# A change to a kernel

A Trainium2 kernel in raw Bass. Each change is traced through the code before it is run; then its result is given, and at the end why.

## The inputs

From the reference program:

~~~python
kernel_name = 'mk_hybrid_d2_jaxref_r8_fc8d51'
~~~

The reference program's inputs, by name, type and shape:

~~~text
L0_attn_a_x: float32 [1, 2048, 128]
L0_attn_a_W_DQ: float32 [128, 32]
L0_attn_a_W_UQ: float32 [32, 128]
L0_attn_a_W_QR: float32 [32, 64]
L0_attn_a_W_DKV: float32 [128, 32]
L0_attn_a_W_UK: float32 [32, 128]
L0_attn_a_W_UV: float32 [32, 128]
L0_attn_a_W_KR: float32 [128, 4]
L0_attn_a_W_O: float32 [128, 128]
L0_attn_b_W_write: float32 [128, 128]
L0_attn_b_W_read: float32 [128, 128]
L0_attn_b_decay: float32 []
L0_attn_b_log_alpha: float32 []
L0_ffn_index_b: int32 [256]
L0_ffn_index_t: int32 [256]
L0_ffn_sw1: float32 [64, 128]
L0_ffn_sb1: float32 [64]
L0_ffn_sw2: float32 [64, 128]
L0_ffn_sb2: float32 [64]
L0_ffn_sw3: float32 [128, 64]
L0_ffn_sb3: float32 [128]
L0_ffn_s_ln_g: float32 [64]
L0_ffn_s_ln_b: float32 [64]
L0_ffn_sg_w: float32 [1, 128]
L0_ffn_sg_b: float32 [1]
L0_ffn_eg_w: float32 [8, 128]
L0_ffn_eg_b: float32 [8]
L0_ffn_exp_bias: float32 [8]
L0_ffn_ew1: float32 [8, 64, 128]
L0_ffn_eb1: float32 [8, 64]
L0_ffn_ew2: float32 [8, 64, 128]
L0_ffn_eb2: float32 [8, 64]
L0_ffn_ew3: float32 [8, 128, 64]
L0_ffn_eb3: float32 [8, 128]
L0_ffn_sel_ln_g: float32 [64]
L0_ffn_sel_ln_b: float32 [64]
L1_attn_a_Wq: float32 [1024, 128]
L1_attn_a_Wk: float32 [1024, 128]
L1_attn_a_Wv: float32 [1024, 128]
L1_attn_a_Wo: float32 [128, 1024]
L1_attn_a_bo: float32 [128]
L1_attn_b_W_qkv: float32 [384, 128]
L1_attn_b_W_out: float32 [128, 128]
L1_ffn_gate_w: float32 [8, 128]
L1_ffn_gate_bias: float32 [8]
L1_ffn_w1: float32 [8, 256, 128]
L1_ffn_w2: float32 [8, 128, 256]
L1_ffn_w3: float32 [8, 256, 128]
L1_ffn_sw1: float32 [256, 128]
L1_ffn_sw2: float32 [128, 256]
L1_ffn_sw3: float32 [256, 128]
~~~

## The kernel

This version passes the check below. Parts that the changes do not touch are left out, as marked.

~~~python
import itertools
from contextlib import ExitStack
import numpy as np
import concourse.bass as bass
from concourse import mybir
ACT = mybir.ActivationFunctionType
ALU = mybir.AluOpType
F32 = mybir.dt.float32
BF16 = mybir.dt.bfloat16
I32 = mybir.dt.int32
F32R = mybir.dt.float32r
AX = mybir.AxisListType
P = 128
S = 2048
T = S // P
G = 4
NB = 512
SPLIT = 4
XO = 4
EPS = 1e-5
STAGES = 8
NH, DH, DR, DL = 16, 8, 4, 32
DQK = DH + DR
# ... lines 24 to 26 left out
NE, FH, M = 8, 64, 256
CD = 64
NX, GI = 9, 256
PARTS = [(0, 0), (0, 1), (1, 0)]
ROWS = [0, 12, 24]
ROWN = 36
# ... lines 33 to 35 left out
        self.tensor, self.words, self.native, self.at = tensor, words, native, 0
    def reset(self):
        self.at = 0
    def take(self, *shape, dtype=None):
        n = int(np.prod(shape))
        words = n if dtype is not BF16 else n // 2
        view = self.tensor[:, self.at:self.at + words]
        self.at += words
        assert self.at <= self.words, (self.at, self.words)
        if dtype not in (None, self.native):
            view = view.bitcast(dtype)
        if len(shape) > 1:
            names = "abcde"[:len(shape)]
            view = view.rearrange(f"p ({' '.join(names)}) -> p {' '.join(names)}",
                                  **{c: n for c, n in zip(names, shape)})
        return view
def program(nc, I, out):
    ctx = ExitStack()
    with ctx:
        def sb(name, shape, dt=F32):
            return ctx.enter_context(nc.sbuf_tensor(name, shape, dt))
        def sem(name):
            return ctx.enter_context(nc.semaphore(name))
        pair = [ctx.enter_context(nc.psum_tensor(f"pair{i}", [P, 2, NB], F32)) for i in range(4)]
        bank = [pair[i // 2][:, i % 2, :] for i in range(8)]
        x = sb("x", [P, T, P])
        xn = sb("xn", [P, T, P])
        xnT = sb("xnT", [P, XO + S])
        ident = sb("ident", [P, P])
# ... lines 65 to 72 left out
        ROUND = 4 * S + 2 * WEIGHTS
        ARENA = 46500 - ROUND
        LATER_AT = 18804
        arena = Arena(sb("arena", [P, ARENA]), ARENA)
        rounded = Arena(sb("rounded", [P, ROUND], F32R), ROUND, F32R)
        xr = rounded.take(2, S)
# ... lines 79 to 95 left out
        def xtile(t):
            return slice(XO + P * t, XO + P * (t + 1))
# ... lines 98 to 132 left out
        def ln_low_group(pool, k, g):
            if k == 7 and g < G - 1:
                pool.wait_ge(g_whi, 3 + g + 1)
            else:
                pool.wait_ge(ln_xnT, 4 * k + g + 1)
            pool.tensor_tensor(xr[:, 1, NB * g:NB * (g + 1)], xnT[:, xcol(g)],
                               xr[:, 0, NB * g:NB * (g + 1)].bitcast(F32), ALU.subtract).then_inc(ln_lo, 1)
# ... lines 140 to 159 left out
        def ln_group_scalar(act, k, g, home=None, high=True):
# ... lines 161 to 164 left out
            act.activation(xnT[:, xcol(g)], home[:, :], ACT.Copy).then_inc(ln_xnT, 1)
# ... lines 166 to 171 left out
        arena.at = T * NH * 32
# ... lines 173 to 187 left out
        arena.at = fold_words
# ... lines 189 to 193 left out
        arena.at = mla_words
# ... lines 195 to 198 left out
        arena.at = mla_words
# ... lines 200 to 275 left out
        def mla_load(sp):
            sp.wait_ge(m_zeroed, 2)
            for half in range(2):
                cols = slice(S // 2 * half, S // 2 * (half + 1))
                for rows in (slice(0, 32), slice(64, 96)):
                    sp.dma_start(cosT[rows, cols], I["cosT"][rows, cols]).then_inc(a_cos[half], 16)
                    sp.dma_start(sinT[rows, cols], I["sinT"][rows, cols]).then_inc(a_cos[half], 16)
            sp.dma_start(m_wo, I["WO"]).then_inc(a_wo2, 16)
        def mla_sync(sp):
# ... lines 285 to 292 left out
            def back(g):
# ... lines 294 to 297 left out
                for side in range(2):
                    for c in range(3):
                        for i in range(2):
                            rows = 48 * (g % 2) + DQK * i
# ... lines 302 to 313 left out
        def rope_add(pool, rows, half, b):
            cols = slice(NB * b, NB * (b + 1))
            pool.tensor_tensor(z[rows, half, cols], z[rows, half, cols], ropes[rows, b % 2], ALU.add).then_inc(a_z, 1)
        def mla_gpsimd(pool, loop_hook):
# ... lines 318 to 323 left out
            for m, (kind, n, h) in enumerate(RING):
# ... lines 325 to 329 left out
                elif kind == "scores":
# ... lines 331 to 333 left out
                    if masked[n]:
                        pool.wait_ge(a_clip, clip_to[m])
                        pool.affine_select(out=pring[:, r, :, c:c + P], in_=pring[:, r, :, c:c + P],
                                           compare_op=ALU.is_ge, fill=0.0, base=0,
                                           pattern=[[0, 2], [1, P]], channel_multiplier=-1).then_inc(a_mask, 1)
                    if h == 1:
                        loop_hook(n)
        def mla_select_gpsimd(pool):
# ... lines 342 to 345 left out
            pool.affine_select(out=low, in_=low, compare_op=ALU.is_ge, fill=0.0, base=-ROWS[1],
                               pattern=[[-64, 2], [-DQK, 2]], channel_multiplier=1).then_inc(m_zeroed, 1)
            pool.wait_ge(m_zeroed, 4)
            pool.affine_select(out=low, in_=low, compare_op=ALU.is_ge, fill=0.0, base=ROWS[1] + DQK - 1,
                               pattern=[[64, 2], [DQK, 2]], channel_multiplier=-1).then_inc(m_zeroed, 1)
# ... lines 351 to 360 left out
        def mla_fold_scalar(act):
# ... lines 362 to 365 left out
            act.activation(m_wv, bank[2][:, 0:P], ACT.Copy).then_inc(a_folded, 1)
        def mla_scalar(act):
            def value_copy(g):
                act.wait_ge(a_v, g + 1)
                act.activation(vpad[:, 4 * g:4 * g + 4, :, 0:DH],
                               bank[6 + g % 2][:, :].rearrange("p (t h d) -> p t h d", t=4, h=NH),
                               ACT.Copy).then_inc(a_vcopied, 1)
# ... lines 373 to 376 left out
            for m, (kind, n, h) in enumerate(RING):
# ... lines 378 to 383 left out
                if kind == "turned":
                    act.activation(attnT, home[m][:, 0, :], ACT.Copy).then_inc(a_exp, 1)
                elif kind == "xnT":
                    act.activation(xnT[:, xcol(h)], home[m][:, 0, :], ACT.Copy).then_inc(a_exp, 1)
                elif kind == "scores":
# ... lines 389 to 393 left out
                    act.activation(pring[:, r % 6, :, c:NB], home[m][:, :, c:NB], ACT.Exp,
                                   scale=float(1.0 / np.sqrt(np.float32(DQK)))).then_inc(a_exp, 1)
# ... lines 396 to 400 left out
                else:
# ... lines 402 to 404 left out
                    act.activation(parts[0:CP, c % 2, :, 0, :], home[m][0:CP, :, :], ACT.Copy).then_inc(a_exp, 1)
# ... lines 406 to 408 left out
            act.activation(oT[:, 0], bank[7][:, :], ACT.Copy).then_inc(a_atc, 1)
            ffn_centred_scalar(act, 1)
        def mla_vector(dve):
# ... lines 412 to 430 left out
            for b in range(G):
# ... lines 432 to 434 left out
                rope(b, pair[b % 3]).then_inc(a_rope, 1)
# ... lines 436 to 441 left out
            def norm_block(j):
# ... lines 443 to 445 left out
                dve.reciprocal(rdenA[:, :].rearrange("p (i h) -> p i h", i=4), o[:, :, :, DH]).then_inc(a_rden, 1)
# ... lines 447 to 453 left out
            for m, (kind, n, h) in enumerate(RING):
# ... lines 455 to 482 left out
                elif kind == "compact":
                    c = compacts.index((kind, n, h))
                    dve.tensor_tensor(parts[0:CP, c % 2, :, 1, :], home[m][0:CP, :, :],
                                      parts[0:CP, c % 2, :, 0, :].bitcast(F32), ALU.subtract).then_inc(a_clip, 1)
# ... lines 487 to 504 left out
        def mla_fold_tensor(pe):
            pe.wait_ge(a_w, 64)
            pe.matmul(bank[0][:, 0:2 * HR], m_dqT[0:DL, :], m_qr2[0:DL, :]).then_inc(a_fold, 1)
            pe.transpose(bank[1][:, 0:DL], m_dkvT[0:DL, :], ident[0:DL, 0:DL]).then_inc(a_fold, 1)
            pe.matmul(bank[2][:, 0:P], m_dkvT[0:DL, :], m_uv[0:DL, :]).then_inc(a_fold, 1)
        def mla_tensor(pe):
# ... lines 511 to 545 left out
            def twist(m):
                _, _, b = RING[m]
                free(m)
                pe.matmul(home[m][0:64, 0, :], m_wab[:, 2, 0:64], xnT[:, xcol(b)]).then_inc(a_scores, 1)
            def prepare(m):
# ... lines 551 to 556 left out
                for side in range(2):
                    rows = slice(64 * side, 64 * side + 64)
# ... lines 559 to 583 left out
            def scores(n):
# ... lines 585 to 590 left out
                for h in range(2):
                    m = place[("scores", n, h)]
                    free(m)
                    for i in range(2):
                        rows = slice(64 * i, 64 * i + ROWN)
# ... lines 596 to 598 left out
            def values(n):
# ... lines 600 to 607 left out
                for head in range(4):
                    r = 2 * n + head // 2
                    ins = pe.matmul(bank[6 + j % 2][32 * head:32 * head + DH + 1, c:NB], vpad[:, kt, 4 * g + head, :],
                                    pring[:, r % 6, head % 2, c:NB], start=(kt == 0), stop=(n == last_unit[(g, qb)]),
                                    tile_position=(0, 32 * head))
# ... lines 613 to 683 left out
        arena.at = resid_words
        f_i1, f_i2 = arena.take(2, M + 2), arena.take(M + 2)
        arena.at = resid_words
        f_bt = arena.take(2, NE + 1, FH, dtype=BF16)
        arena.at = resid_words
# ... lines 689 to 835 left out
        def ffn_centred_scalar(act, part):
# ... lines 837 to 840 left out
            else:
                act.wait_ge(f_fold, 3)
                act.activation(f_w3[0:FH, 4, :], bank[5][0:FH, 0:P], ACT.Copy).then_inc(f_fold, 1)
# ... lines 844 to 859 left out
        def ffn_scalar(act, rep):
            act.wait_ge(f_gath, rep + 1)
            act.activation(f_xm, bank[4][:, 0:M], ACT.Copy).then_inc(f_xmc, 1)
# ... lines 863 to 880 left out
            for m in range(2):
# ... lines 882 to 887 left out
                act.activation(f_moe[:, m, :], bank[5 + 2 * m][:, P:2 * P], ACT.Copy).then_inc(f_moc, 1)
# ... lines 889 to 891 left out
        def ffn_vector(dve, rep):
# ... lines 893 to 937 left out
            dve.tensor_tensor(sc[:, LOG], bank[5][:, 0:2 * (NE + 1)].rearrange("p (m e) -> p m e", m=2),
                              f_bg.unsqueeze(1).broadcast_to([P, 2, NE + 1]), ALU.add).then_inc(f_lg, 1)
# ... lines 940 to 992 left out
        def ffn_gather(pe, rep, g):
# ... lines 994 to 999 left out
            if rep == 0 and g == 1:
                pe.wait_ge(f_fold, 2)
                pe.matmul(bank[5][0:FH, 0:P], f_mid[0:FH, 0:FH], f_w3[0:FH, 4, :])
                for kt in range(5):
                    rows = P if kt < 4 else FH
# ... lines 1005 to 1011 left out
        def ffn_tensor(pe, rep):
# ... lines 1013 to 1051 left out
            def turn_chosen(m):
# ... lines 1053 to 1055 left out
                pe.transpose(bank[5 + 2 * m][0:FH + NE + 1, 0:P], f_z[:, m, 4 * P:], ident[:, :]).then_inc(f_zturn, 1)
            def chosen_out(m):
                pe.wait_ge(f_zc, 2 * rep + m + 1)
                for kt in range(5):
                    rows = P if kt < 4 else FH + NE + 1
# ... lines 1061 to 1089 left out
        arena.at = later_words
# ... lines 1091 to 1096 left out
        arena.at = keep_words
# ... lines 1098 to 1127 left out
        def dla_gpsimd(pool):
# ... lines 1129 to 1132 left out
            pool.iota(b_expoi[:, 2 * P + 1:2 * P + 2], [[1, 1]], base=P, channel_multiplier=0).then_inc(b_iota, 1)
            pool.wait_ge(b_iota, 3)
            pool.affine_select(out=b_pow[:, 0:P], in_=b_pow[:, 0:P], compare_op=ALU.is_ge, fill=0.0, base=-1,
                               pattern=[[1, P]], channel_multiplier=-1).then_inc(b_iota, 1)
            for g in range(G):
                pool.wait_ge(ln_xnT, 8 + g + 1)
                pool.tensor_tensor(b_xdec[:, 4 * g:4 * g + 4, :], xnT[:, xcol(g)].rearrange("p (t n) -> p t n", t=4),
                                   b_pow[:, P:2 * P].unsqueeze(1).broadcast_to([P, 4, P]), ALU.mult).then_inc(b_xd, 1)
# ... lines 1141 to 1168 left out
        def dla_vector(dve):
# ... lines 1170 to 1181 left out
            for g in range(G):
                dve.wait_ge(b_scm, g + 1)
                dve.tensor_tensor(b_sm2[:, 4 * g:4 * g + 4, :], bank[g][:, :].rearrange("p (t n) -> p t n", t=4),
                                  b_pow[:, 0:P].unsqueeze(1).broadcast_to([P, 4, P]), ALU.mult).then_inc(b_smd, 1)
# ... lines 1186 to 1198 left out
        def dla_tensor(pe):
# ... lines 1200 to 1202 left out
            for g in range(G):
                pe.wait_ge(ln_xnT, 8 + g + 1)
                for i in range(4):
                    ins = pe.matmul(bank[g][:, P * i:P * (i + 1)], xnT[:, xtile(4 * g + i)], b_wv)
# ... lines 1207 to 1209 left out
                for i in range(4):
                    ins = pe.transpose(bank[4 + g % 2][:, P * i:P * (i + 1)], xnT[:, shifted(4 * g + i)], ident[:, :])
                ins.then_inc(b_wt, 1)
            for g in range(G):
                pe.wait_ge(b_vc, g + 1)
                for i in range(4):
                    t = 4 * g + i
                    ins = pe.matmul(bank[g][:, P * i:P * (i + 1)], xnT[:, shifted(t)], xnT[:, xtile(t)])
# ... lines 1218 to 1235 left out
        arena.at = LATER_AT
# ... lines 1237 to 1241 left out
        c_wvT = arena.take(NH, CD)
        c_woT = arena.take(NH // 2, P)
        c_bo = arena.take(P)
        c_wnat_words = arena.at
        c_wnat = arena.take(2, NH // 2, P)
        rounded.at = 4 * S
        g_w = [rounded.take(NX * GI) for _ in range(3)]
# ... lines 1249 to 1255 stand in the diff
            sp.dma_start(c_wqkT, I["C_wqkT"]).then_inc(qk_load, 16)
            sp.dma_start(d_w, I["D_w"]).then_inc(later_load, 16)
            sp.dma_start(g_gw, I["G_gw"]).then_inc(later_load, 16)
            sp.dma_start(g_gb, I["G_gb"].partition_broadcast(P)).then_inc(later_load, 16)
            sp.dma_start(g_pref, I["F_pref"].partition_broadcast(P)).then_inc(later_load, 16)
            sp.wait_ge(x_ready, 16)
            sp.dma_start(c_wnat, I["C_wnat"]).then_inc(later_load, 16)
            sp.dma_start(c_bo, I["C_bo"].partition_broadcast(P)).then_inc(later_load, 16)
# ... lines 1264 to 1279 stand in the diff
        c_diag = arena.take(2 * NH)
        c_rr = arena.take(2 * NH)
        c_ch = arena.take(NH)
        c_ones = arena.take(P)
        c_mask = arena.take(P)
        c_cnt = arena.take(P)
        c_cnti = arena.take(P, dtype=I32)
# ... lines 1287 to 1298 stand in the diff
        c_kv = arena.take(NH, CD)
        c_vhT = arena.take(NH // 2, P)
        assert arena.at >= ffn_words
        c_wqkT = arena.take(2, NH * CD)
        arena.at -= 2 * NH * CD
        c_s = arena.take(NH, P)
        work_words = arena.at
        arena.at = raw_words
        g_raw = arena.take(2, NX * GI)
        arena.at = work_words
        c_wr = []
# ... lines 1310 to 1315 stand in the diff
        c_consts = sem("c_consts")
        c_qk = sem("c_qk")
        c_sqd = sem("c_sqd")
# ... lines 1319 to 1324 stand in the diff
        c_apc = sem("c_apc")
        c_whi = sem("c_whi")
        c_wlo = sem("c_wlo")
# ... lines 1328 to 1333 left out
        c_vhd = sem("c_vhd")
        c_kvm = sem("c_kvm")
        c_kvd = sem("c_kvd")
# ... lines 1337 to 1373 stand in the diff
                xg = x[:, 4 * g:4 * g + 4, :]
                ins = pool.tensor_tensor(xg, xg, c_bo.unsqueeze(1).broadcast_to([P, 4, P]), ALU.add)
# ... lines 1376 to 1387 stand in the diff
                for i in range(4):
                    hs = slice(4 * i, 4 * i + 4)
                    pool.wait_ge(c_apc, 4 * t + i + 1)
                    if t:
                        pool.wait_ge(c_dm, t)
                    pool.tensor_tensor(c_z[:, hs, :], c_a[:, hs, :],
                                       c_cum[:, P * t:P * (t + 1)].unsqueeze(1).broadcast_to([P, 4, P]), ALU.mult
                                       ).then_inc(c_zd, 1)
                if t and t % 4 == 0:
# ... lines 1397 to 1402 stand in the diff
                act.activation(c_wr[side][:, 0], c_wqkT[:, side], ACT.Copy).then_inc(c_whi, 1)
        def cla_scalar(act):
            ln_group_scalar(act, 4, 0)
            ln_group_scalar(act, 4, 1)
            for n in range(2 * T):
                if n in (2, 4):
                    ln_group_scalar(act, 4, n // 2 + 1)
                act.wait_ge(c_qk, n + 1)
                if n >= 2:
# ... lines 1412 to 1422 stand in the diff
                        act.wait_ge(c_num, 4 * t)
                        act.wait_ge(c_zd, 4 * t)
# ... lines 1425 to 1434 stand in the diff
                act.activation(c_v[:, t % 2].rearrange("p (a h) d -> p a (h d)", a=2), pair[2][:, :, :],
# ... lines 1436 to 1448 stand in the diff
                dve.tensor_tensor(c_wr[side][:, 1], c_wqkT[:, side], c_wr[side][:, 0].bitcast(F32), ALU.subtract
                                  ).then_inc(c_wlo, 1)
        def cla_vector(dve):
            c = lambda ins: link(dve, dve_done, "dve_done", ins)
            for n in range(2 * T):
                dve.wait_ge(c_sqd, n + 1)
                side, t = divmod(n, T)
                dve.tensor_reduce(c_n2[:, t, NH * side:NH * (side + 1)],
                                  c_sq[:, n % 2, :].rearrange("p (h d) -> p h d", d=CD), AX.X, ALU.add
                                  ).then_inc(c_n2d, 1)
            dve.wait_ge(c_n2d, 2 * T)
            dve.tensor_reduce(c_mx, c_n2.rearrange("p t h -> p h t"), AX.X, ALU.max).then_inc(c_norm, 1)
            dve.wait_ge(c_consts, 2)
            dve.tensor_copy(c_cnt, c_cnti)
            dve.wait_ge(c_norm, 2)
            dve.tensor_reduce(c_r[0:2 * NH, 0:1], bank[4][0:2 * NH, 0:P], AX.X, ALU.max).then_inc(c_norm, 1)
            dve.wait_ge(c_norm, 4)
            dve.tensor_scalar(c_diag[0:2 * NH, :], ident[0:2 * NH, 0:2 * NH], c_r[0:2 * NH, 1:2], None, ALU.mult
                              ).then_inc(c_norm, 1)
            dve.wait_ge(c_norm, 6)
            c(dve.tensor_copy(c_rr, bank[4][:, 128:128 + 2 * NH]))
            c(dve.tensor_tensor(c_ch, c_rr[:, 0:NH], c_rr[:, NH:2 * NH], ALU.mult))
            for n, i in enumerate(A_ORDER):
# ... lines 1472 to 1474 left out
                dve.tensor_tensor(hs, bank[i].rearrange("p (h n) -> p h n", h=4),
                                  ch.unsqueeze(2).broadcast_to([P, 4, P]), ALU.mult).then_inc(c_asd, 1)
            dve.wait_ge(ln_xnT, 20)
            def running_sum(g):
                if g:
                    dve.wait_ge(c_cumd, g)
                dve.tensor_tensor_scan(c_cum[:, NB * g:NB * (g + 1)], xnT[:, xcol(g)], c_zero[:, 0:NB],
                                       c_cum[:, NB * g - 1:NB * g] if g else 0.0, ALU.add, ALU.add).then_inc(c_cumd, 1)
# ... lines 1483 to 1492 stand in the diff
                    dve.wait_ge(c_consts, 3)
                dve.wait_ge(c_out, t + 1)
                ins = dve.tensor_tensor(x[:, t, :], bank[7][:, 0:P], x[:, t, :], ALU.add)
                ins.then_inc(x_ready if t % 4 == 3 else c_xadd, 1)
            for t in range(T):
                for i in range(4):
                    hs = slice(4 * i, 4 * i + 4)
# ... lines 1500 to 1502 left out
                    dve.tensor_tensor(c_ar[:, 1, hs, :], bank[i].rearrange("p (h n) -> p h n", h=4),
                                      c_ar[:, 0, hs, :].bitcast(F32), ALU.subtract).then_inc(c_alo, 1)
                if t:
                    outputs(t - 1)
                for i in range(4):
                    hs = slice(4 * i, 4 * i + 4)
                    dve.wait_ge(c_scm, 4 * t + i + 1)
                    dve.scalar_tensor_tensor(c_s[:, hs, :], bank[i].rearrange("p (h n) -> p h n", h=4), 1.0,
                                             c_mask.unsqueeze(1).broadcast_to([P, 4, P]), ALU.add, ALU.mult
# ... lines 1512 to 1514 left out
                else:
                    for g in range(1, G):
                        running_sum(g)
# ... lines 1518 to 1524 stand in the diff
                        ln_moment(dve, 5, g)
                    elif phase == 1:
                        ln_normalise(dve, 5, g)
                    elif phase == 3:
                        gate_steps(dve, 0, g, (0,), bank[5])
                if t in (8, 12):
# ... lines 1531 to 1539 stand in the diff
                        dve.wait_ge(c_kvm, 4 * t + i + 1)
                        own = bank[i][:, 0:4 * CD].rearrange("p (h d) -> p h d", h=4)
                        if t:
# ... lines 1543 to 1550 stand in the diff
            moe_low(dve, 0, 0)
            update(T - 1)
            ln_moment(dve, 5, G - 1)
# ... lines 1554 to 1558 left out
        def cla_tensor(pe):
# ... lines 1560 to 1562 left out
            for n in range(2 * T):
# ... lines 1564 to 1572 left out
                for a in range(2):
                    for q, (v, w) in enumerate(PARTS):
                        ins = pe.matmul(pair[(n + 2) % 3][:, a, :], xr[:, v, P * t:P * (t + 1)],
                                        c_wr[side][:, w, NB * a:NB * (a + 1)], start=(q == 0), stop=(q == 2))
                ins.then_inc(c_qk, 1)
            pe.wait_ge(c_sqd, 2 * T - 2)
            pe.wait_ge(later_load, LATER)
            for n, i in enumerate(A_ORDER):
                if n == 2:
                    pe.wait_ge(c_sqd, 2 * T)
                rows = slice(CD * (i // 2), CD * (i // 2 + 1))
                for j in range(4):
                    ins = pe.matmul(bank[i][:, P * j:P * (j + 1)], c_wnat[rows, 0, 4 * (i % 2) + j, :],
                                    c_wnat[rows, 1, 4 * (i % 2) + j, :])
                ins.then_inc(c_am, 1)
                if n == 2:
                    pe.wait_ge(c_norm, 1)
                    pe.transpose(bank[4][0:2 * NH, 0:P], c_mx, ident[:, :]).then_inc(c_norm, 1)
            pe.wait_ge(c_norm, 5)
            pe.matmul(bank[4][:, 128:128 + 2 * NH], c_ones[0:2 * NH, :], c_diag[0:2 * NH, :]).then_inc(c_norm, 1)
            ends = c_cum.rearrange("p (t n) -> p t n", n=P)[:, 0:T - 1, P - 1]
            def ends_of_chunks():
                pe.wait_ge(c_cumd, G)
                for j in range(NH // 2):
                    ins = pe.matmul(bank[5][:, T * j + 1:T * (j + 1)], c_wvT[:, 2 * j:2 * j + 2, :], ends)
                ins.then_inc(c_norm, 1)
            def project(t):
                for i in range(4):
                    if t == 0:
                        pe.wait_ge(c_asd, (3, 4, 4, 4)[i])
                    elif t < T:
                        pe.wait_ge(c_kvd, 4 * (t - 1) + i + 1)
# ... lines 1605 to 1624 stand in the diff
                    ins = pe.matmul(bank[7][:, 0:P], c_vhT[:, j, :], c_woT[:, j, :], start=(j == 0), stop=(j == NH // 2 - 1))
# ... lines 1626 to 1643 stand in the diff
                pe.wait_ge(c_vc, t + 1)
                if t >= 6 and t % 4 == 2:
                    ln_group_tensor(pe, 5, (t - 6) // 4, bank[5])
# ... lines 1647 to 1650 left out
                for j in range(NH // 2):
# ... lines 1652 to 1656 left out
                    if t:
                        for i in range(2):
                            pe.matmul(o[CD * i:CD * (i + 1), :], c_kv[:, 2 * j + i, :], c_a[:, 2 * j + i, :],
                                      start=True, stop=False, tile_position=(0, CD * i))
                    if j % 2 == 0:
                        pe.wait_ge(c_scd, 4 * t + j // 2 + 1)
                    for i in range(2):
                        ins = pe.matmul(o[CD * i:CD * (i + 1), :], c_v[:, t % 2, 2 * j + i, :], c_s[:, 2 * j + i, :],
# ... lines 1665 to 1685 stand in the diff
        g_wb0 = arena.take(NE, NB)
        g_s = arena.take(3, NB)
        g_yT = arena.take(2, NB)
        assert arena.at <= 8576
        arena.at = 8576
# ... lines 1691 to 1693 left out
        arena.at = c_wnat_words
# ... lines 1695 to 1699 left out
        rounded.at = XR_WORDS
        g_hh = rounded.take(4, 2, NB)
# ... lines 1702 to 1709 left out
        g_h1 = sem("g_h1")
        g_h3 = sem("g_h3")
        g_silu = sem("g_silu")
# ... lines 1713 to 1719 left out
        STEPS = [(b, e) for b in range(G) for e in range(NX)]
        HALVES = [(b, e, i) for b, e in STEPS for i in range(2)]
        NHALF = len(HALVES)
        ends = {b: max(m for m, h in enumerate(HALVES) if h[0] == b) for b in range(G)}
        begins = {b: min(m for m, h in enumerate(HALVES) if h[0] == b) for b in range(G)}
# ... lines 1725 to 1729 left out
        def gate_logits(pe, rep, part, home):
            pe.wait_ge(ln_xnT, 20 + 8 * rep + part + 1)
            for i in range(4):
                ins = pe.matmul(home[:, NE * i:NE * (i + 1)], xnT[:, xtile(4 * part + i)], g_gw)
            ins.then_inc(g_gate, 1)
        def gate_turn(pe, rep, part, home):
            pe.wait_ge(g_wtd, 4 * rep + part + 1)
            pe.transpose(home[0:4 * NE, 0:P], g_wt[:, part].rearrange("p e t -> p (e t)"), ident[:, :]).then_inc(g_wtt, 1)
        def gate_exponent(act, rep, part):
            ts = slice(4 * part, 4 * part + 4)
            act.wait_ge(g_gd, 4 * rep + part + 1)
            act.activation(g_lg[:, 2, ts], g_lg[:, 1, ts], ACT.Exp).then_inc(g_ge, 1)
        def gate_turned(act, rep, part, home):
            act.wait_ge(g_wtt, 4 * rep + part + 1)
            act.activation(g_wT[0:4 * NE, part, :], home[0:4 * NE, 0:P], ACT.Copy).then_inc(g_wTd, 1)
        def gate_steps(dve, rep, part, steps, home=None):
            c = lambda ins: link(dve, dve_done, "dve_done", ins)
            ts = slice(4 * part, 4 * part + 4)
            L = g_lg[:, :, ts, :]
            red = g_red[:, :, ts]
            over = lambda col: col.unsqueeze(2).broadcast_to([P, 4, NE])
            along = lambda row: row.unsqueeze(1).broadcast_to([P, 4, NE])
# ... lines 1752 to 1757 left out
            if 0 in steps:
# ... lines 1759 to 1761 left out
                dve.tensor_tensor(L[:, 1], lg, over(red[:, 0]), ALU.subtract).then_inc(g_gd, 1)
            if 1 in steps:
                dve.wait_ge(g_ge, 4 * rep + part + 1)
                c(dve.tensor_reduce(red[:, 1], L[:, 2], AX.X, ALU.add))
                c(dve.reciprocal(red[:, 2], red[:, 1]))
# ... lines 1767 to 1777 left out
        def moe_up(pe, rep, m):
# ... lines 1779 to 1783 left out
            for a in range(2):
# ... lines 1785 to 1788 left out
                for q, (w, v) in enumerate(PARTS):
                    source = (g_w, g_wlo)[w][a]
                    ins = pe.matmul(bank[mm % 2] if a == 0 else bank[2 + mm % 4],
                                    source[:, GI * e + P * i:GI * e + P * (i + 1)],
                                    xr[:, v, NB * b:NB * (b + 1)], start=(q == 0), stop=(q == 2))
# ... lines 1794 to 1800 left out
        def moe_high(act, rep, m):
# ... lines 1802 to 1805 left out
            act.activation(g_hh[:, mm % 4, 0, :], bank[2 + mm % 4], ACT.Copy).then_inc(g_hi, 1)
# ... lines 1807 to 1815 left out
        def moe_low(dve, rep, m):
            mm = NHALF * rep + m
            dve.wait_ge(g_hi, mm + 1)
            dve.tensor_tensor(g_hh[:, mm % 4, 1, :], bank[2 + mm % 4], g_hh[:, mm % 4, 0, :].bitcast(F32),
                              ALU.subtract).then_inc(g_lo, 1)
        def moe_sync(sp, rep):
# ... lines 1822 to 1824 left out
            def get(b):
                sp.wait_ge(g_wst, 16 * (4 * rep + b + 1))
                if b >= 2:
                    sp.wait_ge(g_sw, NWEIGHTED * rep + weighted[ends[b - 2]])
                elif rep == 0 and b == 0:
# ... lines 1830 to 1835 stand in the diff
                    if 4 * rep + b:
                        sp.wait_ge(g_wbl[q], 16 * (4 * rep + b))
                    src = g_wd[rep, b, 8 * q:8 * (q + 1), :].rearrange("r n -> (r n)")
# ... lines 1839 to 1843 left out
        def moe_gpsimd(pool, rep):
            for m, (b, e, i) in enumerate(HALVES):
# ... lines 1846 to 1857 left out
        def moe_scalar(act, rep):
            k = 5 + 2 * rep
            def result(b):
# ... lines 1861 to 1863 left out
                act.activation(g_yT[:, b % 2, :], bank[6 + b % 2], ACT.Copy).then_inc(g_yc, 1)
# ... lines 1865 to 1908 left out
        def moe_tensor(pe, rep):
# ... lines 1910 to 1916 left out
            def down(m):
# ... lines 1918 to 1920 left out
                if m == begins[b]:
                    if b == 0:
                        if rep == 1:
# ... lines 1924 to 1929 stand in the diff
                        pe.wait_ge(x_ready, 4 * k + b - 1)
                for q, (w, v) in enumerate(PARTS):
                    source = (g_w, g_wlo)[w][2]
                    ins = pe.matmul(bank[6 + b % 2], source[:, GI * e + P * i:GI * e + P * (i + 1)], g_hh[:, mm % 4, v, :],
                                    start=(m == begins[b] and q == 0), stop=(m == ends[b] and q == 2))
                ins.then_inc(g_dn, 1)
            def turn(b):
                pe.wait_ge(g_yc, 4 * rep + b + 1)
                for i in range(4):
                    ins = pe.transpose(bank[6 + b % 2][:, P * i:P * (i + 1)], g_yT[:, b % 2, P * i:P * (i + 1)], ident[:, :])
# ... lines 1940 to 1962 left out
        rounded.at = XR_WORDS
        d_aT = rounded.take(2, S)
        d_v = arena.take(T, P)
        d_p = arena.take(2, S)
# ... lines 1967 to 1982 left out
        SC7 = float(np.float32(1.0) / np.sqrt(np.float32(P)))
        def soft_scalar(act):
            act.wait_ge(d_fold, 1)
            act.activation(d_a, bank[0][:, 0:P], ACT.Copy)
            act.activation(d_b, bank[0][:, P:2 * P], ACT.Copy).then_inc(d_fold, 1)
            for n in range(8):
                act.wait_ge(d_pre, n + 1)
                dst = d_aT[:, 0, NB * n:NB * (n + 1)] if n < 4 else d_v[:, 4 * (n - 4):4 * (n - 3), :].rearrange("p t n -> p (t n)")
                act.activation(dst, bank[n % 4], ACT.Copy).then_inc(d_prec, 1)
            def turned(t):
                for i in range(2):
# ... lines 1994 to 1997 left out
                    act.activation(d_pT[:, i, :], bank[4 + i], ACT.Copy).then_inc(d_trA, 1)
            for t in range(T):
# ... lines 2000 to 2008 left out
                for a in range(2):
                    act.activation(d_p[:, t % 2, 2 * NB * a:2 * NB * (a + 1)].rearrange("p (a n) -> p a n", a=2),
                                   pair[a][:, :, :], ACT.Exp, bias=d_m[:, t, 3:4], scale=SC7,
# ... lines 2012 to 2014 left out
            def keep_high(g):
                act.activation(xr[:, 0, NB * g:NB * (g + 1)], xnT[:, xcol(g)], ACT.Copy).then_inc(g_whi, 1)
# ... lines 2017 to 2021 left out
        def soft_vector(dve):
# ... lines 2023 to 2043 left out
            for n in range(4):
                dve.wait_ge(d_prec, n + 1)
                dve.tensor_tensor(d_aT[:, 1, NB * n:NB * (n + 1)], bank[n],
                                  d_aT[:, 0, NB * n:NB * (n + 1)].bitcast(F32), ALU.subtract).then_inc(d_low, 1)
            for t in range(T):
                for a in range(2):
                    dve.wait_ge(d_s, 2 * t + a + 1)
                    dve.tensor_reduce(d_m[:, t, a:a + 1], pair[a][:, :, :], AX.XY, ALU.max).then_inc(d_max, 1)
# ... lines 2052 to 2177 left out
        def _(pool):
            pool.memset(cosT, 1.0).then_inc(m_zeroed, 1)
            pool.memset(ident[:, :], 0.0).then_inc(ident_done, 1)
            pool.memset(mhalf[:, :], -0.5).then_inc(ident_done, 1)
            pool.wait_ge(ident_done, 2)
            pool.affine_select(out=ident[:, :], in_=ident[:, :], compare_op=ALU.not_equal, fill=1.0, base=0,
                               pattern=[[-1, P]], channel_multiplier=1).then_inc(ident_done, 1)
# ... lines 2185 to 2289 left out
def host_layout(inputs):
# ... lines 2291 to 2339 left out
    for kt in range(4):
        for half in range(2):
            rows = slice(FH * half, FH * (half + 1))
# ... lines 2343 to 2351 left out
    for name, rows in (("F_ib", f("L0_ffn_index_b")), ("F_it", f("L0_ffn_index_t"))):
# ... lines 2353 to 2383 left out
~~~

## The check

Each version is built for the chip and then run in the instruction-level simulator with its race detector on. The run must end, and the outputs must be finite and agree with the reference within bounds. A version can fail by a data race, a semaphore race, a deadlock, NaN or inf, wrong values, a read of memory that it has not written, or a refusal by the build. The simulator fills memory that was never written with NaN and refuses most reads of bytes that still belong to an earlier tile.

## Change 1, to the kernel above

~~~diff
--- before.py
+++ after.py
@@ -1249,7 +1249,7 @@
         g_wlo = [rounded.take(NX * GI) for _ in range(3)]
         later_load = sem("later_load")
         qk_load = sem("qk_load")
-        g_stage = [sem(f"g_stage{i}") for i in range(2)]
+        g_stage = [sem(f"g_stage{i}") for i in range(3)]
         g_split = sem("g_split")
         def later_weights(sp):
             sp.wait_ge(x_ready, 4)
@@ -1264,16 +1264,16 @@
             sp.dma_start(c_wvT, I["C_wvT"]).then_inc(later_load, 16)
             sp.dma_start(c_woT, I["C_woT"]).then_inc(later_load, 16)
             for j in range(3):
-                if j == 2:
-                    sp.wait_ge(g_split, 1)
                 source = I["G_w13"][:, j].rearrange("p e h -> p (e h)") if j < 2 else I["G_w2"].rearrange("p e a n -> p (e a n)")
-                sp.dma_start(g_raw[:, j % 2, :], source).then_inc(g_stage[j % 2], 16)
+                sp.dma_start(raw_of(j), source).then_inc(g_stage[j], 16)
         LATER = 128
         arena.reset()
         c_as = arena.take(NH, P)
         c_sq = arena.take(2, NH * CD)
         arena.at -= 2 * NH * CD
         c_z = arena.take(NH, P)
+        c_vs = arena.take(NH // 2, T)
+        arena.at -= T * NH // 2
         c_n2 = arena.take(T, 2 * NH)
         c_mx = arena.take(2 * NH)
         c_r = arena.take(4)
@@ -1287,12 +1287,8 @@
         c_cum = arena.take(S)
         c_zero = arena.take(NB)
         arena.at -= NB
-        c_rep = arena.take(NH // 2, P)
-        c_den = arena.take(2, P)
-        arena.at += S - (NH // 2 + 2) * P
-        c_unit = arena.take(4, 32)
-        c_sel = arena.take(NH // 2, P)
-        c_vs = arena.take(NH // 2, T)
+        c_rep = arena.take(2, NB)
+        g_raw2 = arena.take(NX * GI)
         raw_words = arena.at
         c_v = arena.take(2, NH, CD)
         c_a = arena.take(NH, P)
@@ -1310,6 +1306,8 @@
         for words in (4 * S + 2 * NX * GI, 4 * S + 5 * NX * GI):
             rounded.at = words
             c_wr.append(rounded.take(2, NH * CD))
+        rounded.at = 4 * S + 2 * NX * GI
+        c_wvr = rounded.take(2, NH * CD)
         rounded.at = XR_WORDS
         c_ar = rounded.take(2, NH, P)
         assert arena.at <= LATER_AT, arena.at
@@ -1319,6 +1317,8 @@
         c_n2d = sem("c_n2d")
         c_norm = sem("c_norm")
         c_cumd = sem("c_cumd")
+        c_wvd = sem("c_wvd")
+        c_rcd = sem("c_rcd")
         c_am = sem("c_am")
         c_asd = sem("c_asd")
         c_apm = sem("c_apm")
@@ -1337,37 +1337,26 @@
         c_zd = sem("c_zd")
         c_dm = sem("c_dm")
         c_rdd = sem("c_rdd")
-        c_rpm = sem("c_rpm")
-        c_rpc = sem("c_rpc")
         c_out = sem("c_out")
         c_xadd = sem("c_xadd")
         g_whi = sem("g_whi")
+        raw_of = lambda j: g_raw[:, j] if j < 2 else g_raw2
         def split_high(act, j):
-            act.wait_ge(g_stage[j % 2], 16 * (j // 2 + 1))
-            act.activation(g_w[j], g_raw[:, j % 2, :], ACT.Copy).then_inc(g_whi, 1)
-        def split_low(pool, j, c=slice(0, NX * GI)):
+            act.wait_ge(g_stage[j], 16)
+            act.activation(g_w[j], raw_of(j), ACT.Copy).then_inc(g_whi, 1)
+        def split_low(pool, j):
             pool.wait_ge(g_whi, j + 1)
-            ins = pool.tensor_tensor(g_wlo[j][:, c], g_raw[:, j % 2, c], g_w[j][:, c].bitcast(F32), ALU.subtract)
-            if c.stop == NX * GI:
-                ins.then_inc(g_split, 1)
+            pool.tensor_tensor(g_wlo[j], raw_of(j), g_w[j].bitcast(F32), ALU.subtract).then_inc(g_split, 1)
         A_ORDER = (2, 3, 0, 1)
         def cla_gpsimd(pool):
             pool.wait_ge(x_ready, 16)
             pool.memset(c_ones, 1.0)
             pool.memset(c_zero, 0.0)
             pool.memset(c_mask, 1.0)
-            pool.memset(c_unit, 0.0)
-            for j in range(NH // 2):
-                row = 32 * (j // 2) + 2 * (j % 2)
-                pool.tensor_copy(c_sel[:, j].rearrange("p (h n) -> p h n", h=2),
-                                 ident[:, row:row + 2].unsqueeze(2).broadcast_to([P, 2, CD]))
             pool.iota(c_cnti, [[1, P]], base=1, channel_multiplier=0).then_inc(c_consts, 1)
             pool.wait_ge(c_consts, 1)
             pool.affine_select(out=c_mask, in_=c_mask, compare_op=ALU.is_ge, fill=0.0, base=0,
-                               pattern=[[1, P]], channel_multiplier=-1)
-            for j in range(4):
-                ins = pool.memset(c_unit[:, j, j:j + 1], 1.0)
-            ins.then_inc(c_consts, 1)
+                               pattern=[[1, P]], channel_multiplier=-1).then_inc(c_consts, 1)
             pool.wait_ge(later_load, LATER)
             pool.wait_ge(ln_xn, 20)
             for g in range(G):
@@ -1376,12 +1365,11 @@
             ins.then_inc(c_consts, 1)
             for j in range(2):
                 split_low(pool, j)
-            pool.wait_ge(c_qk, 2 * T)
-            split_low(pool, 2, slice(0, 1536))
+            pool.wait_ge(c_wvd, 1)
+            pool.tensor_tensor(c_wvr[:, 1], c_wvT.rearrange("p h d -> p (h d)"), c_wvr[:, 0].bitcast(F32), ALU.subtract
+                               ).then_inc(c_wvd, 1)
             pool.wait_ge(c_norm, 3)
             pool.tensor_tensor(c_r[0:2 * NH, 1:2], c_r[0:2 * NH, 0:1], mhalf[0:2 * NH, 0:1], ALU.pow).then_inc(c_norm, 1)
-            pool.wait_ge(c_asd, 1)
-            split_low(pool, 2, slice(1536, NX * GI))
             for t in range(T):
                 if t % 4 == 0:
                     pool.wait_ge(c_cumd, t // 4 + 1)
@@ -1397,6 +1385,7 @@
                     ln_rstd_group(pool, 5, t // 4 - 1)
                 if t >= 6 and t % 4 == 2:
                     ln_low_group(pool, 5, (t - 6) // 4)
+            split_low(pool, 2)
         def cla_high(act):
             act.wait_ge(qk_load, 16)
             for side in range(2):
@@ -1412,11 +1401,14 @@
                     act.wait_ge(c_n2d, n - 1)
                 act.activation(c_sq[:, n % 2, :].rearrange("p (a n) -> p a n", a=2), pair[(n + 2) % 3][:, :, :],
                                ACT.Square).then_inc(c_sqd, 1)
-                if n in (12, 18, 26):
-                    split_high(act, (12, 18, 26).index(n))
+                if n == 22:
+                    act.wait_ge(later_load, LATER)
+                    act.activation(c_wvr[:, 0], c_wvT.rearrange("p h d -> p (h d)"), ACT.Copy).then_inc(c_wvd, 1)
+                if n in (12, 18):
+                    split_high(act, (12, 18).index(n))
             for t in range(T):
                 if t == 0:
-                    act.wait_ge(g_split, 3)
+                    act.wait_ge(g_split, 2)
                 for i in range(4):
                     act.wait_ge(c_apm, 4 * t + i + 1)
                     if t:
@@ -1425,10 +1417,6 @@
                     src = bank[i].rearrange("p (h n) -> p h n", h=4)
                     act.activation(c_a[:, 4 * i:4 * i + 4, :], src, ACT.Copy)
                     act.activation(c_ar[:, 0, 4 * i:4 * i + 4, :], src, ACT.Copy).then_inc(c_apc, 1)
-                if t:
-                    act.wait_ge(c_rpm, t)
-                    act.activation(c_rep.rearrange("p (a j) n -> p a (j n)", a=2), pair[2][:, :, :], ACT.Copy
-                                   ).then_inc(c_rpc, 1)
                 act.wait_ge(c_vm, t + 1)
                 if t >= 2:
                     act.wait_ge(c_kvm, 4 * (t - 1))
@@ -1436,13 +1424,13 @@
                                ACT.Copy).then_inc(c_vc, 1)
                 if t >= 6 and t % 4 == 2:
                     ln_group_scalar(act, 5, (t - 6) // 4, bank[5])
+                if t == T - 1:
+                    split_high(act, 2)
                 if t in (7, 11, 15):
                     gate_exponent(act, 0, (t - 7) // 4)
                 if t == 12:
                     gate_turned(act, 0, 0, bank[5])
             moe_silu(act, 0, 0)
-            act.wait_ge(c_rpm, T)
-            act.activation(c_rep.rearrange("p (a j) n -> p a (j n)", a=2), pair[2][:, :, :], ACT.Copy).then_inc(c_rpc, 1)
         def cla_low(dve):
             for side in range(2):
                 dve.wait_ge(c_whi, side + 1)
@@ -1483,10 +1471,11 @@
             running_sum(0)
             def outputs(t):
                 dve.wait_ge(c_num, 4 * t + 4)
-                dve.wait_ge(c_rpc, t + 1)
+                dve.wait_ge(c_rcd, t + 1)
                 for j in range(NH // 2):
                     ins = dve.scalar_tensor_tensor(c_vhT[:, j, :], bank[6 + j // 4][:, P * (j % 4):P * (j % 4 + 1)],
-                                                   c_vs[:, j, t:t + 1], c_rep[:, j, :], ALU.add, ALU.mult)
+                                                   c_vs[:, j, t:t + 1], c_rep[:, j // 4, P * (j % 4):P * (j % 4 + 1)],
+                                                   ALU.add, ALU.mult)
                 ins.then_inc(c_vhd, 1)
             def update(t):
                 if t == 0:
@@ -1518,7 +1507,8 @@
                     dve.memset(c_vs[:, :, 0:1], 0.0)
                     dve.wait_ge(c_norm, 7)
                     dve.tensor_copy(c_vs[:, :, 1:T],
-                                    bank[5][:, 0:T * NH // 2].rearrange("p (j t) -> p j t", t=T)[:, :, 1:T])
+                                    bank[5][:, 0:T * NH // 2].rearrange("p (j t) -> p j t", t=T)[:, :, 1:T]
+                                    ).then_inc(c_norm, 1)
                 if t >= 4:
                     g, phase = t // 4 - 1, t % 4
                     if phase == 0:
@@ -1531,9 +1521,6 @@
                     gate_steps(dve, 0, t // 4 - 2, (1, 2))
                 if t in (9, 13):
                     gate_steps(dve, 0, t // 4 - 2, (3, 4))
-                dve.wait_ge(c_dm, t + 1)
-                c(dve.scalar_tensor_tensor(c_den[:, 0], bank[4][:, 0:P], float(P * t), c_cnt, ALU.add, ALU.add))
-                dve.reciprocal(c_den[:, 1], c_den[:, 0]).then_inc(c_rdd, 1)
                 if t < T - 1:
                     for i in range(4):
                         hs = slice(4 * i, 4 * i + 4)
@@ -1543,8 +1530,16 @@
                             dve.wait_ge(c_kvd, 4 * t)
                             dve.tensor_tensor(c_kv[:, hs, :], own, c_kv[:, hs, :], ALU.add).then_inc(c_kvd, 1)
                         else:
-                            dve.wait_ge(g_split, 3)
+                            dve.wait_ge(g_split, 2)
                             dve.tensor_copy(c_kv[:, hs, :], own).then_inc(c_kvd, 1)
+                dve.wait_ge(c_dm, t + 1)
+                for a in range(2):
+                    dve.scalar_tensor_tensor(c_rep[:, a].rearrange("p (j n) -> p j n", j=4),
+                                             bank[4 + a].rearrange("p (j n) -> p j n", j=4), float(P * t),
+                                             c_cnt.unsqueeze(1).broadcast_to([P, 4, P]), ALU.add, ALU.add
+                                             ).then_inc(c_rdd, 1)
+                dve.wait_ge(c_rdd, 2 * t + 2)
+                dve.reciprocal(c_rep, c_rep).then_inc(c_rcd, 1)
             outputs(T - 1)
             moe_times(dve, 0, 0)
             moe_times(dve, 0, 1)
@@ -1605,20 +1600,22 @@
                     for j in range(4):
                         ins = pe.matmul(bank[i][:, P * j:P * (j + 1)], c_as[:, 4 * i + j, :], xnT[:, xtile(t)])
                     ins.then_inc(c_apm, 1)
-            def repeat(t):
-                pe.wait_ge(c_rdd, t + 1)
+            def sums(t):
                 if t >= 6 and t % 4 == 2:
                     pe.wait_ge(ln_xnT, 20 + (t - 6) // 4 + 1)
                 if t >= 7 and t % 4 == 3:
                     pe.wait_ge(g_gd, (t - 7) // 4 + 1)
                 if t == 12:
                     pe.wait_ge(g_wTd, 1)
-                for q in range(NH // 4):
-                    for a in range(2):
-                        rows, j = slice(CD * a, CD * (a + 1)), 4 * a + q
-                        ins = pe.matmul(bank[4 + a][:, P * q:P * (q + 1)], c_sel[rows, j], c_den[rows, 1],
-                                        tile_position=(CD * a, 0))
-                ins.then_inc(c_rpm, 1)
+                if t == 0:
+                    pe.wait_ge(c_norm, 8)
+                for j in range(NH // 2):
+                    if j % 2 == 0:
+                        pe.wait_ge(c_zd, 4 * t + j // 2 + 1)
+                    for i in range(2):
+                        ins = pe.matmul(bank[4 + j // 4][CD * i:CD * (i + 1), P * (j % 4):P * (j % 4 + 1)],
+                                        c_ones[:, 0:CD], c_z[:, 2 * j + i, :], tile_position=(0, CD * i))
+                ins.then_inc(c_dm, 1)
             def finish(t):
                 pe.wait_ge(c_vhd, t + 1)
                 for j in range(NH // 2):
@@ -1626,18 +1623,20 @@
                 ins.then_inc(c_out, 1)
             for t in range(T):
                 project(t)
-                if t:
-                    repeat(t - 1)
                 for i in range(4):
                     pe.wait_ge(c_alo, 4 * t + i + 1)
                     for q, (v, w) in enumerate(PARTS):
                         ins = pe.matmul(bank[i], xr[:, v, P * t:P * (t + 1)], c_ar[:, w, 4 * i:4 * i + 4, :],
                                         start=(q == 0), stop=(q == 2))
                     ins.then_inc(c_scm, 1)
-                if t:
-                    pe.wait_ge(c_rpc, t)
+                if t == 0:
+                    pe.wait_ge(c_wvd, 2)
                 for a in range(2):
-                    ins = pe.matmul(pair[2][:, a, :], xnT[:, xtile(t)], c_wvT[:, 8 * a:8 * (a + 1), :])
+                    if t:
+                        pe.wait_ge(c_rdd, 2 * (t - 1) + a + 1)
+                    for q, (v, w) in enumerate(PARTS):
+                        ins = pe.matmul(bank[4 + a], xr[:, v, P * t:P * (t + 1)], c_wvr[:, w, NB * a:NB * (a + 1)],
+                                        start=(q == 0), stop=(q == 2))
                 ins.then_inc(c_vm, 1)
                 if t:
                     finish(t - 1)
@@ -1665,21 +1664,15 @@
                                         start=(t == 0), stop=True, tile_position=(0, CD * i))
                     if j % 2 == 1:
                         ins.then_inc(c_num, 1)
-                pe.wait_ge(c_zd, 4 * t + 4)
-                for j in range(4):
-                    for i in range(4):
-                        ins = pe.matmul(bank[4][32 * i:32 * (i + 1), 0:P], c_unit[:, j, :], c_z[:, 4 * i + j, :],
-                                        start=(j == 0), stop=(j == 3), tile_position=(0, 32 * i))
-                ins.then_inc(c_dm, 1)
                 if t == 0:
                     ends_of_chunks()
+                sums(t)
                 if t < T - 1:
                     for i in range(4):
                         pe.matmul(bank[i][:, 0:4 * CD], xn[:, t, :], c_v[:, t % 2, 4 * i:4 * i + 4, :]).then_inc(c_kvm, 1)
             moe_up(pe, 0, 0)
-            repeat(T - 1)
             moe_up(pe, 0, 1)
-            pe.wait_ge(c_rpc, T)
+            pe.wait_ge(c_rdd, 2 * T)
             moe_up(pe, 0, 2)
             finish(T - 1)
         arena.reset()
@@ -1830,6 +1823,7 @@
                     sp.wait_ge(c_dm, T)
                 elif rep == 0:
                     sp.wait_ge(x_ready, 20)
+                    sp.wait_ge(g_split, 3)
                 else:
                     sp.wait_ge(g_sw, NWEIGHTED)
                 for q in range(4):
@@ -1924,6 +1918,7 @@
                             pe.wait_ge(g_gd, 4 * rep + 3)
                         else:
                             pe.wait_ge(c_vhd, T)
+                            pe.wait_ge(g_split, 3)
                     elif b == 1:
                         pe.wait_ge(g_wTd, 4 * rep + 4)
                     else:
~~~

### Trace

1. The diff, hunk by hunk:
- `g_stage` grows from 2 to 3 semaphores, and `g_raw` part 2 goes to `raw_of(2) = g_raw2` without the `g_split` wait.
- `c_vs` moves between `c_z` and `c_n2`, with a rollback.
- `c_rep` becomes `[2, NB]`. `g_raw2` is added, and `c_den`, `c_unit` and `c_sel` go.
- `c_wvr` is placed in `rounded` at `4*S + 2*NX*GI`. `c_wvd` and `c_rcd` are new; `c_rpm` and `c_rpc` go.
- GpSimd: constants go, `c_wvr` low part is added, and `split_low(2)` moves after the chunk loop.
- ScalarE: `c_wvr` high part at n == 22, `split_high(2)` at t == 15, and the `c_rep` copies go.
- VectorE: `outputs` waits on `c_rcd`, the `c_vs` copy raises `c_norm`, and denominators are read from banks 4 and 5.
- TensorE: `repeat` becomes `sums`, V becomes a three-part product, and the tail waits `c_rdd`.
- `moe_sync` and `down` gain waits on `g_split` 3.

2. Arena words from `arena.reset()`:
- `c_as` 0–2048, `c_z` 2048–4096 and `c_vs` 4096–4224.
- The rollback is `T*NH//2 = 128`, so `c_n2` is 4096–4608.
- `c_mx`, `c_r`, `c_diag`, `c_rr` and `c_ch` take 116, to 4724. `c_ones` is to 4852, `c_mask` to 4980, `c_cnt` to 5108, `c_cnti` to 5236.
- `c_cum` runs to 7284, `c_rep` to 8308 and `g_raw2` to 10612.
- The old tail after `c_cum` was 2048+128+1024+128 = 3328, and the new one is 1024+2304 = 3328. `raw_words` is unchanged, and the end stays at 18804 = `LATER_AT`.

3. Does `c_vs` damage `c_n2`? The `c_mx` reduction reads `c_n2` and raises `c_norm` to 1. TensorE waits for that and raises 2, which VectorE awaits long before `dve.memset(c_vs[:, :, 0:1], 0.0)`. This pair is ordered.

4. Does `c_rep` overwrite `c_zero` too early? The first `c_rep` write waits `c_dm` 1. TensorE raises that after `ends_of_chunks`, which waits `c_cumd` 4, so all scans have ended.

5. `c_norm` by count: 1 reduction, 2 transpose, 3 maximum, 4 power, 5 diagonal, 6 matmul, 7 chunk ends, 8 the `c_vs` copy. `sums(0)` waits 8 before reusing bank 5. VectorE waits 7, which TensorE raised just before `sums(0)`. No cycle arises there.

6. `c_wvr` occupies 2048 words of the 2304 of `g_w[2]`, where `c_wr[0]` also begins. ScalarE at n = 22 has waited `c_qk` 23, so side 0 (n = 0..15) is finished. GpSimd raises `c_wvd` to 2 after waiting 1, and TensorE waits 2 before the first V product. `split_high(2)` at t = 15 follows `c_vm` 16, so the last V product has read `c_wvr`. `split_low(2)` waits `g_whi` 3.

7. Banks 4 and 5. For t = 1, V in bank 4 waits `c_rdd` 1 and in bank 5 waits 2. In a middle trip, t = 8, the values are 15 and 16. VectorE raises two per trip, 32 at the end. `sums(t)` follows `c_vc` t+1, so V has been copied out. The tail waits 32 before `moe_up(pe, 0, 2)`, the first to use bank 4 (`2 + mm % 4`). The banks are covered.

8. `outputs(t)` waits `c_rcd` t+1, raised by the reciprocal. The in-place reciprocal waits `c_rdd` 2t+2, so its inputs have landed. The matmul operands of `sums` are legal: K = 128, M = 64, column tiles 0 and 64.

9. What else uses the moved `c_vs` words? After `cla_tensor` the printed text is `arena.reset()`, then `g_wb0 = arena.take(NE, NB)`, 0–4096, then `g_s = arena.take(3, NB)`, 4096–5632. Slot 0 of `g_s` is 4096–4608, which contains all of `c_vs`. Previously `c_vs` stood at 10484–10612, outside `g_s`.

10. Is the last read of `c_vs` ordered before the first `g_s` write? `outputs(T - 1)` on VectorE reads `c_vs[:, j, t:t + 1]`, words 4096 + 16j + 15, after `c_num` 64 and `c_rcd` 16. ScalarE runs `moe_silu(act, 0, 0)` straight after its t = 15 trip. Its input comes from `moe_up(pe, 0, 0)`, which TensorE issues directly after `sums(15)`, with the `c_rdd` wait only before `moe_up(pe, 0, 2)`. VectorE still has two denominator adds, a wide reciprocal and then `outputs(15)` after `c_dm` 16.

11. The body of `moe_silu` is left out. Could it wait for `outputs(15)`? It is unchanged. In the old code it preceded ScalarE's last `c_rep` copy, which raised `c_rpc` 16, and `outputs(15)` waited for that. A wait inside `moe_silu` on `outputs(15)` would have closed a cycle, so none can be there. The same holds for `moe_up(pe, 0, 0)`, which came before `repeat(T - 1)`, on which that copy depended. The destination line is unseen, but `g_s` is the three-slot buffer between silu and the product, `g_hh` being filled from banks `2 + mm % 4`. Step 0 writing slot 0 is the natural reading.

12. A neighbouring place: `c_cnt`, 4980–5108, lies in slot 1 of `g_s`, 4608–5120. Formerly `moe_up(pe, 0, 1)` followed `repeat(T - 1)`, which waited `c_rdd` 16, after the last `c_cnt` read. Now `moe_up(pe, 0, 1)` has no such wait before it, while the t = 15 adds read `c_cnt` after `c_dm` 16. The silu of step 1 can therefore write over `c_cnt` with no printed line ordering it.

13. `g_raw2` against later buffers: words from 8576 are assigned on lines left out. The new `g_split` 3 waits in `moe_sync` fit a later buffer there, but nothing more can be settled. The `g_wb0` load waits `c_dm` T, which now follows the last `c_z` read.

14. The engines are independent and order each other only through semaphores, as the Trainium skill's architecture page states. Steps 9 to 11 leave a ScalarE write and a VectorE read of the same SBUF words unordered on every schedule, and step 12 adds a second pair. The counts and waits elsewhere close. The forecast is a data race on `c_vs` against `g_s`, or on `c_cnt` against `g_s`; the residual doubt is the unprinted destination of `moe_silu`.

Verdict before the run: it fails with a data race (chance of passing: 12 in 100).

### Result

The version failed with a data race.

~~~text
RaceCondition: Single-core race (core 0)
WRITE(arena) without proper synchronization with prior op READ(arena) which is DVE instruction #1478, but this WRITE is only synchronized with DVE instructions through #1476.
Prior Instruction I-6734 : DVE TensorScalarPtr out=[dt.float32@arena_set+7796:[[24484, 128], [1, 512]]] in=[dt.float32@pair2_set+512:[[1024, 128], [1, 512]], 1920, dt.float32@arena_set+4980:[[24484, 128], [0, 4], [1, 128]]] op0=AluOpType.add reverse0=False op1=AluOpType.add reverse1=False apply_transpose=False is_tensor_scalar_addr=False is_scalar_tensor_tensor=True is_tensor_tensor_scan=False negate_second_output=False  update:S[c_rdd]++1
Current Instruction I-3043 : ACT Activation wait:S[g_h1]>=2 out=[dt.float32@arena_set+4608:[[24484, 128], [1, 512]]] in=[dt.float32@pair0_set+512:[[1024, 128], [1, 512]], 0, 1, 0] func=ActivationFunctionType.Silu  update:S[g_silu]++1
~~~

## Trying a fix

Step 12 found it: ScalarE's write at 4608 (`g_h1` 2) is slot 1 of `g_s`, VectorE's read at 4980 is `c_cnt`. Step 10's `c_vs` pair needs mending too. Waiting `c_vhd` T before the first silu orders both pairs, since `outputs(T - 1)` follows the adds.

~~~diff
--- before.py
+++ after.py
@@ -1431,4 +1431,5 @@
                 if t == 12:
                     gate_turned(act, 0, 0, bank[5])
+            act.wait_ge(c_vhd, T)
             moe_silu(act, 0, 0)
         def cla_low(dve):
~~~

`outputs(T - 1)` raises `c_vhd` to 16 after its last `c_vs` read and after both `c_cnt` reads. It needs `c_num` 64 and `c_rcd` 16, neither of which depends on a silu, so the wait closes no cycle; `moe_times` comes later. No space total changes. The remaining risk is a second fault around `g_raw2`, whose later overlap from word 8576 is unprinted, or a gate buffer placed there. The new `g_split` waits make that less likely. Chance of passing: 83 in 100.

The patched version passed the check.

The run confirms that one `act.wait_ge(c_vhd, T)` is enough for the check; the patched version was not run on a chip. It cures the reported fault and also orders step 10's `c_vs` pair, which no run reported or tested alone. It gives up the overlap of the first silu with `outputs(T - 1)`. Placing `c_vs` and `c_cnt` outside the words of `g_s` would be another place to mend; step 2 shows this layout already reaching `LATER_AT` with no word to spare.

## Why change 1 failed

`c_cnt` was protected before the change by `repeat(T - 1)` ahead of `moe_up(pe, 0, 1)`: its `c_rdd` wait made the input of the second silu imply that the read was over. The rule is from the Trainium skill's architecture page: engines order each other through semaphores alone, and unsynchronised access is a real hazard. A chip could read overwritten counts (not run).

The trace in hindsight. The forecast was right. Step 12 decided it, and steps 9 to 11 found the other pair. Step 14 put `c_vs` first, but the message names `c_cnt`.

The `c_vs` fault rests on an inferred destination for step 0. The message settles where step 1 writes, which makes slot 0 for step 0 likely, but no run reported that pair. The patched version orders it as well. Step 13's left-out users of the words from 8576 raised nothing in the patched version's run, which passed.

To carry over. When a change deletes or moves a wait on one engine, or moves a buffer, list every buffer whose reuse that wait also ordered and every later user of the moved buffer's new words, including constants sharing words with the next phase's arena, and recheck each against the new first writer.
